# A change to a kernel

A Trainium2 kernel in raw Bass. Each change is traced through the code before it is run; then its result is given, and at the end why.

## The inputs

From the reference program:

~~~python
kernel_name = 'mk_dlrm_tower_d1_rec_r8_303dd6'
~~~

The reference program's inputs, by name, type and shape:

~~~text
dense_ctx: float32 [1024, 16]
ids: int32 [1024, 32]
tbl_0: float32 [12500, 64]
tbl_1: float32 [125000, 64]
tbl_2: float32 [1000, 64]
tbl_3: float32 [12500, 64]
tbl_4: float32 [12500, 64]
tbl_5: float32 [125000, 64]
tbl_6: float32 [12500, 64]
tbl_7: float32 [125000, 64]
tbl_8: float32 [1000, 64]
tbl_9: float32 [1000, 64]
tbl_10: float32 [1000, 64]
tbl_11: float32 [1000, 64]
tbl_12: float32 [1250, 64]
tbl_13: float32 [1000, 64]
tbl_14: float32 [1250, 64]
tbl_15: float32 [12500, 64]
tbl_16: float32 [1250, 64]
tbl_17: float32 [1000, 64]
tbl_18: float32 [12500, 64]
tbl_19: float32 [1250, 64]
tbl_20: float32 [12500, 64]
tbl_21: float32 [12500, 64]
tbl_22: float32 [1250, 64]
tbl_23: float32 [1000, 64]
tbl_24: float32 [1250, 64]
tbl_25: float32 [1250, 64]
tbl_26: float32 [1000, 64]
tbl_27: float32 [1000, 64]
tbl_28: float32 [1000, 64]
tbl_29: float32 [1000, 64]
tbl_30: float32 [1000, 64]
tbl_31: float32 [1000, 64]
W_top1: float32 [512, 512]
b_top1: float32 [512]
W_top2: float32 [512, 256]
b_top2: float32 [256]
W_top3: float32 [256, 1]
L0_rec_kernel: float32 [64, 496, 64]
~~~

## The kernel

This version passes the check below.

~~~python
from contextlib import ExitStack
import numpy as np
import concourse.bass as bass
from concourse import mybir
F32 = mybir.dt.float32
I32 = mybir.dt.int32
ALU = mybir.AluOpType
ACT = mybir.ActivationFunctionType
AX_X = mybir.AxisListType.X
P = 128
FIELDS = 32
EMBED = 64
BATCH = 1024
DENSE = 16
HID1, HID2 = 512, 256
TILES = BATCH // P
PAIRS = FIELDS * (FIELDS - 1) // 2
HALVES = 2
SLOTS = 8
BANK = SLOTS * EMBED
GROUPS = 4
GROUP = FIELDS // GROUPS
GROUP_PAIRS = GROUP // 2
def full(m, c):
    return [(m, SLOTS * c, SLOTS, 0)]
def ragged(a):
    m, i = GROUP_PAIRS * a, SLOTS * a
    return [(m + 1, i, 3, 0), (m + 2, i, 5, 3)], [(m, i, 1, 0), (m + 3, i, 7, 1)]
def plan_blocks():
    order = ["SS", "STSTSS", "TSTSTSTSTS", "TSTTSTTSTTSTTS"]
    blocks = []
    for a in range(GROUPS):
        x, y = ragged(a)
        fulls = [full(GROUP_PAIRS * a + d, c) for d in range(GROUP_PAIRS) for c in range(a)]
        turned = [fulls.pop(0) for _ in range(order[a].count("T"))]
        straight = [x, *fulls, y]
        blocks += [(turned.pop(0), True) if kind == "T" else (straight.pop(0), False) for kind in order[a]]
    return blocks
PLAN = plan_blocks()
BLOCKS = [b for b, _ in PLAN]
TURNED = [t for _, t in PLAN]
NB = len(BLOCKS)
NT = sum(TURNED)
NS = NB - NT
T_INDEX = [sum(TURNED[:n]) for n in range(NB)]
S_INDEX = [n - T_INDEX[n] for n in range(NB)]
TURNED_AT = [n for n in range(NB) if TURNED[n]]
GROUP_OF = [max(m for m, _, _, _ in b) // GROUP_PAIRS for b in BLOCKS]
FIRST = [GROUP_OF.index(g) for g in range(GROUPS)]
LOW = SLOTS // 2
ON_DVE = 4
USLOTS = 3
SRING = 5
TRING = 10
EMBS = 3
def places(n):
    out = []
    for half in range(HALVES):
        for m, i0, w, at in BLOCKS[n]:
            out += [(half * SLOTS + at + d, i0 + d, 2 * m + half) for d in range(w) if i0 + d < 2 * m + half]
    return out
def act_slots(n):
    return [s for s, _, _ in places(n) if s < HALVES * SLOTS - ON_DVE]
ACT_COLUMN = [sum(len(act_slots(k)) for k in range(n) if not TURNED[k]) for n in range(NB)]
ON_ACT = sum(len(act_slots(n)) for n in range(NB) if not TURNED[n])
STRAIGHT = ON_ACT + NS * ON_DVE
S_CHUNKS = (STRAIGHT + DENSE) // P
T_CHUNKS = NT * HALVES * SLOTS // P
CHUNKS = S_CHUNKS + T_CHUNKS
QUAD = 32
SUMS = P // 2
assert (STRAIGHT + DENSE) % P == 0 and (NT * HALVES * SLOTS) % P == 0 and CHUNKS == 4
assert FIRST == sorted(FIRST)
def sum_place(g):
    return g // SUMS, QUAD * (g % (P // QUAD)), g % SUMS // (P // QUAD)
def pair_row(i, j):
    return i * (2 * FIELDS - i - 1) // 2 + j - i - 1
def w1_rows():
    straight = [n for n in range(NB) if not TURNED[n]]
    rows = [pair_row(i, j) for n in straight for s, i, j in places(n) if s in act_slots(n)]
    rows += [pair_row(i, j) for n in straight for s, i, j in places(n) if s not in act_slots(n)]
    rows += range(PAIRS, PAIRS + DENSE)
    rows += [None] * (T_CHUNKS * P)
    for n in range(NB):
        if TURNED[n]:
            (m, i0, _, _), = BLOCKS[n]
            for half in range(HALVES):
                for d in range(SLOTS):
                    chunk, quad, place = sum_place((T_INDEX[n] * HALVES + half) * LOW + d // 2)
                    rows[(S_CHUNKS + chunk) * P + quad + 2 * place + d % 2] = pair_row(i0 + d, 2 * m + half)
    return rows
K_PER_LOAD = 2
CHUNK = NT // T_CHUNKS
HALF = CHUNK // 2
LATE_SUMS_AT = (0, 2)
MLP_AT = {5: "spread", 8: "hidden1", 11: "hidden2", 13: "logit"}
SUMS_AT = (20, 22)
TURN_AT = {24: 0, 26: 1, 28: 2, 30: 3}
def bank_steps():
    steps = []
    for t in range(TILES):
        for n in range(NB):
            if t == 0 and n in FIRST:
                steps.append((f"turn{FIRST.index(n)}", 0))
            if t > 0 and n == LATE_SUMS_AT[1]:
                steps.append(("sums1", t - 1))
            if t > 0 and n in MLP_AT:
                steps.append((MLP_AT[n], t - 1))
            if n == SUMS_AT[1]:
                steps.append(("sums0", t))
            if t + 1 < TILES and n in TURN_AT:
                steps.append((f"turn{TURN_AT[n]}", t + 1))
    return steps + [(step, TILES - 1) for step in ("sums1", *MLP_AT.values())]
BANK_STEP = {step: at for at, step in enumerate(bank_steps())}
READY = {step: at for at, step in enumerate((s for s in bank_steps() if "sums" not in s[0]), 1)}
def build(nc, ids, tables, k_pairs, dense, w1, b1, w2, b2, w3, ident, pick, out):
    with ExitStack() as ctx:
        def sb(name, shape, dt=F32):
            return ctx.enter_context(nc.sbuf_tensor(name, shape, dt))
        def sem(name):
            return ctx.enter_context(nc.semaphore(name))
        k_sb = sb("k_sb", [P, NB * BANK])
        emb = [sb(f"emb{u}", [P, FIELDS * EMBED]) for u in range(EMBS)]
        emb_t = [sb(f"emb_t{u}", [P, FIELDS // 2, P]) for u in range(2)]
        prod_s = [sb(f"prod_s{s}", [P, HALVES * BANK]) for s in range(SRING)]
        prod_t = [sb(f"prod_t{s}", [P, HALVES * BANK]) for s in range(TRING)]
        h0 = [sb(f"h0_{t}", [P, STRAIGHT + DENSE]) for t in range(TILES)]
        h0_t = sb("h0_t", [P, 4, P])
        h1_t = sb("h1_t", [P, 4, P])
        h2_t = sb("h2_t", [P, 2, P])
        y_row = sb("y_row", [1, BATCH])
        w1_sb = sb("w1_sb", [P, 4, HID1])
        w2_sb = sb("w2_sb", [P, 4, HID2])
        w3_sb = sb("w3_sb", [P, 2])
        b1_sb = sb("b1_sb", [P, 4])
        b2_sb = sb("b2_sb", [P, 2])
        id_sb = sb("id_sb", [P, P])
        pick_sb = sb("pick_sb", [P, 62])
        ids_sb = sb("ids_sb", [P, TILES, FIELDS], I32)
        u_ps = [ctx.enter_context(nc.psum_tensor(f"u_ps{s}", [P, HALVES * BANK], F32)) for s in range(USLOTS)]
        side_ps = ctx.enter_context(nc.psum_tensor("side_ps", [P, 4, P], F32))
        acc_ps = ctx.enter_context(nc.psum_tensor("acc_ps", [P, 2, 2 * P], F32))
        ids_loaded = sem("ids_loaded")
        id_loaded = sem("id_loaded")
        weights_loaded = sem("weights_loaded")
        dense_loaded = sem("dense_loaded")
        gathered = [[sem(f"gathered{b}_{g}") for g in range(GROUPS)] for b in range(EMBS)]
        k_loaded = [sem(f"k_loaded{c}") for c in range(NB // K_PER_LOAD)]
        u_ready = sem("u_ready")
        multiplied = sem("multiplied")
        summed_v = sem("summed_v")
        summed_a = sem("summed_a")
        acc_copied = sem("acc_copied")
        picked = sem("picked")
        side_ready = sem("side_ready")
        side_copied = sem("side_copied")
        stored = sem("stored")
        block = ctx.enter_context(nc.Block())
        @block.gpsimd
        def _(pool):
            pool.wait_ge(ids_loaded, 16)
            for t in range(TILES):
                if t >= EMBS:
                    pool.wait_ge(multiplied, (t - EMBS + 1) * NB)
                for f in range(FIELDS):
                    nc.gpsimd.indirect_dma_start(
                        emb[t % EMBS][:, f * EMBED:(f + 1) * EMBED], None, tables[f],
                        bass.IndirectOffsetOnAxis(ap=ids_sb[:, t, f:f + 1], axis=0),
                    ).then_inc(gathered[t % EMBS][f // GROUP], 16)
        @block.sync
        def _(sp):
            sp.dma_start(ids_sb[:], ids.rearrange("(t p) f -> p t f", p=P)).then_inc(ids_loaded, 16)
            sp.dma_start(id_sb[:], ident).then_inc(id_loaded, 16)
            for c in range(NB // K_PER_LOAD):
                cols = slice(c * K_PER_LOAD * BANK, (c + 1) * K_PER_LOAD * BANK)
                sp.dma_start(k_sb[:, cols], k_pairs[:, cols]).then_inc(k_loaded[c], 16)
                if c == 3:
                    sp.dma_start(pick_sb[:], pick).then_inc(id_loaded, 16)
            for t in range(TILES):
                sp.dma_start(h0[t][:, STRAIGHT:], dense[bass.ts(t, P), :]).then_inc(dense_loaded, 16)
            sp.dma_start(w1_sb[:], w1.rearrange("(c p) n -> p c n", p=P)).then_inc(weights_loaded, 16)
            sp.dma_start(w2_sb[:], w2.rearrange("(c p) n -> p c n", p=P)).then_inc(weights_loaded, 16)
            sp.dma_start(w3_sb[:], w3).then_inc(weights_loaded, 16)
            sp.dma_start(b1_sb[:], b1).then_inc(weights_loaded, 16)
            sp.dma_start(b2_sb[:], b2).then_inc(weights_loaded, 16)
            for t in range(TILES):
                sp.wait_ge(side_copied, BANK_STEP["logit", t] + 1)
                sp.dma_start(out[:, bass.ts(t, P)], y_row[:, bass.ts(t, P)]).then_inc(stored, 16)
            sp.wait_ge(stored, 16 * TILES)
        @block.scalar
        def _(act):
            def copy_turned(t, g):
                act.wait_ge(side_ready, READY[f"turn{g}", t])
                if t >= 2:
                    act.wait_ge(multiplied, (t - 1) * NB)
                nc.scalar.activation(emb_t[t % 2][:, g * GROUP_PAIRS:(g + 1) * GROUP_PAIRS], side_ps[:], ACT.Copy,
                                     ).then_inc(side_copied, 1)
            def sum_block(t, n):
                act.wait_ge(multiplied, t * NB + n + 1)
                product = prod_s[(t * NS + S_INDEX[n]) % SRING]
                for at, s in enumerate(act_slots(n)):
                    slot = product[:, s * EMBED:(s + 1) * EMBED]
                    column = ACT_COLUMN[n] + at
                    last = nc.scalar.activation(slot, slot, ACT.Copy, accum_out=acc_ps[:, t % 2, column:column + 1])
                last.then_inc(summed_a, 1)
            def copy_acc(t):
                act.wait_ge(summed_a, (t + 1) * NS)
                nc.scalar.activation(h0[t][:, :ON_ACT], acc_ps[:, t % 2, :ON_ACT], ACT.Copy).then_inc(acc_copied, 1)
            def copy_sums(t, chunk):
                act.wait_ge(picked, t * NT + (chunk + 1) * CHUNK)
                nc.scalar.activation(h0_t[:, S_CHUNKS + chunk], side_ps[:, 0], ACT.Copy).then_inc(side_copied, 1)
            def mlp_step(t, step):
                act.wait_ge(side_ready, READY[step, t])
                if step == "spread":
                    last = nc.scalar.activation(h0_t[:, :S_CHUNKS], side_ps[:, :S_CHUNKS], ACT.Copy)
                elif step == "hidden1":
                    for m in range(4):
                        last = nc.scalar.activation(h1_t[:, m], side_ps[:, m], ACT.Relu, bias=b1_sb[:, m:m + 1])
                elif step == "hidden2":
                    for m in range(2):
                        last = nc.scalar.activation(h2_t[:, m], side_ps[:, m], ACT.Relu, bias=b2_sb[:, m:m + 1])
                else:
                    last = nc.scalar.activation(y_row[:, bass.ts(t, P)], side_ps[0:1, 0], ACT.Copy)
                last.then_inc(side_copied, 1)
            for t in range(TILES):
                if t == 1:
                    act.wait_ge(weights_loaded, 80)
                for n in range(NB):
                    if t == 0 and n in FIRST:
                        copy_turned(0, FIRST.index(n))
                    if t > 0 and n == 1:
                        copy_acc(t - 1)
                    if t > 0 and n == LATE_SUMS_AT[1]:
                        copy_sums(t - 1, 1)
                    if t > 0 and n in MLP_AT:
                        mlp_step(t - 1, MLP_AT[n])
                    if n == SUMS_AT[1]:
                        copy_sums(t, 0)
                    if t + 1 < TILES and n in TURN_AT:
                        copy_turned(t + 1, TURN_AT[n])
                    if not TURNED[n]:
                        sum_block(t, n)
            copy_acc(TILES - 1)
            copy_sums(TILES - 1, 1)
            for step in MLP_AT.values():
                mlp_step(TILES - 1, step)
        @block.vector
        def _(dve):
            def multiply(t, n):
                dve.wait_ge(u_ready, t * NB + n + 1)
                u = u_ps[(t * NB + n) % USLOTS][:].rearrange("p (h x) -> p h x", h=HALVES)
                if TURNED[n]:
                    at = t * NT + T_INDEX[n]
                    if at >= TRING:
                        dve.wait_ge(picked, at - TRING + 1)
                    (_, i0, _, _), = BLOCKS[n]
                    low = emb_t[t % 2][:, i0 // 2:i0 // 2 + LOW, :].rearrange("p k b -> p (k b)")
                    last = nc.vector.tensor_tensor(
                        prod_t[at % TRING][:].rearrange("p (h x) -> p h x", h=HALVES), u,
                        low.unsqueeze(1).to_broadcast([P, HALVES, BANK]), ALU.mult)
                else:
                    at = t * NS + S_INDEX[n]
                    if at >= SRING:
                        dve.wait_ge(summed_a, at - SRING + 1)
                        dve.wait_ge(summed_v, at - SRING + 1)
                    product = prod_s[at % SRING][:].rearrange("p (h x) -> p h x", h=HALVES)
                    for _, i0, w, s in BLOCKS[n]:
                        cols = slice(s * EMBED, (s + w) * EMBED)
                        low = emb[t % EMBS][:, i0 * EMBED:(i0 + w) * EMBED]
                        last = nc.vector.tensor_tensor(
                            product[:, :, cols], u[:, :, cols],
                            low.unsqueeze(1).to_broadcast([P, HALVES, w * EMBED]), ALU.mult)
                last.then_inc(multiplied, 1)
            def sum_block(t, n):
                dve.wait_ge(multiplied, t * NB + n + 1)
                product = prod_s[(t * NS + S_INDEX[n]) % SRING]
                cols = slice((HALVES * SLOTS - ON_DVE) * EMBED, HALVES * SLOTS * EMBED)
                column = ON_ACT + S_INDEX[n] * ON_DVE
                nc.vector.tensor_reduce(h0[t][:, column:column + ON_DVE],
                                        product[:, cols].rearrange("p (n e) -> p n e", e=EMBED), AX_X, ALU.add,
                                        ).then_inc(summed_v, 1)
            for t in range(TILES):
                for n in range(NB):
                    multiply(t, n)
                    if n > 0 and not TURNED[n - 1]:
                        sum_block(t, n - 1)
                if not TURNED[NB - 1]:
                    sum_block(t, NB - 1)
        @block.tensor
        def _(pe):
            def side_free(step, t):
                if BANK_STEP[step, t] > 0:
                    pe.wait_ge(side_copied, BANK_STEP[step, t])
            def turn_group(t, g):
                pe.wait_ge(gathered[t % EMBS][g], 16 * GROUP * (t // EMBS + 1))
                side_free(f"turn{g}", t)
                for d in range(GROUP_PAIRS):
                    m = GROUP_PAIRS * g + d
                    last = nc.tensor.transpose(side_ps[:, d], emb[t % EMBS][:, 2 * m * EMBED:(2 * m + 2) * EMBED],
                                               id_sb[:])
                last.then_inc(side_ready, 1)
            def block_u(t, n):
                at = t * NB + n
                pe.wait_ge(side_copied, BANK_STEP[f"turn{GROUP_OF[n]}", t] + 1)
                if at >= USLOTS:
                    pe.wait_ge(multiplied, at - USLOTS + 1)
                if t == 0:
                    pe.wait_ge(k_loaded[n // K_PER_LOAD], 16)
                u = u_ps[at % USLOTS]
                for m, _, w, s in BLOCKS[n]:
                    if TURNED[n]:
                        for d in range(LOW):
                            for half in range(HALVES):
                                rows = slice(half * EMBED, (half + 1) * EMBED)
                                last = nc.tensor.matmul(
                                    u[:, half * BANK + d * P:half * BANK + (d + 1) * P],
                                    k_sb[rows, n * BANK + d * P:n * BANK + (d + 1) * P],
                                    emb_t[t % 2][rows, m], start=True, stop=True)
                        continue
                    for half in range(HALVES):
                        rows = slice(half * EMBED, (half + 1) * EMBED)
                        last = nc.tensor.matmul(
                            u[:, half * BANK + s * EMBED:half * BANK + (s + w) * EMBED],
                            emb_t[t % 2][rows, m],
                            k_sb[rows, n * BANK + s * EMBED:n * BANK + (s + w) * EMBED], start=True, stop=True)
                last.then_inc(u_ready, 1)
            def pick_sums(t, chunk, half):
                if half == 0:
                    side_free(f"sums{chunk}", t)
                for b in range(half * HALF, (half + 1) * HALF):
                    at = t * NT + chunk * CHUNK + b
                    pe.wait_ge(multiplied, t * NB + TURNED_AT[chunk * CHUNK + b] + 1)
                    for d in range(HALVES * LOW):
                        _, quad, place = sum_place(b * HALVES * LOW + d)
                        last = nc.tensor.matmul(side_ps[quad:quad + QUAD, 0],
                                                pick_sb[:, 30 - 2 * place:62 - 2 * place],
                                                prod_t[at % TRING][:, d * P:(d + 1) * P],
                                                start=(place == 0), stop=(place == QUAD // 2 - 1))
                    last.then_inc(picked, 1)
            def mlp_step(t, step):
                side_free(step, t)
                if step == "spread":
                    pe.wait_ge(summed_v, (t + 1) * NS)
                    pe.wait_ge(acc_copied, t + 1)
                    for c in range(S_CHUNKS):
                        last = nc.tensor.transpose(side_ps[:, c], h0[t][:, c * P:(c + 1) * P], id_sb[:])
                elif step == "hidden1":
                    for m in range(4):
                        for c in range(4):
                            last = nc.tensor.matmul(side_ps[:, m], w1_sb[:, c, m * P:(m + 1) * P], h0_t[:, c],
                                                    start=(c == 0), stop=(c == 3))
                elif step == "hidden2":
                    for m in range(2):
                        for c in range(4):
                            last = nc.tensor.matmul(side_ps[:, m], w2_sb[:, c, m * P:(m + 1) * P], h1_t[:, c],
                                                    start=(c == 0), stop=(c == 3))
                else:
                    for c in range(2):
                        last = nc.tensor.matmul(side_ps[0:1, 0], w3_sb[:, c:c + 1], h2_t[:, c],
                                                start=(c == 0), stop=(c == 1))
                last.then_inc(side_ready, 1)
            pe.wait_ge(id_loaded, 32)
            for t in range(TILES):
                if t == 1:
                    pe.wait_ge(weights_loaded, 80)
                    pe.wait_ge(dense_loaded, 16 * TILES)
                for n in range(NB):
                    if t == 0 and n in FIRST:
                        turn_group(0, FIRST.index(n))
                    block_u(t, n)
                    if t > 0 and n in LATE_SUMS_AT:
                        pick_sums(t - 1, 1, LATE_SUMS_AT.index(n))
                    if t > 0 and n in MLP_AT:
                        mlp_step(t - 1, MLP_AT[n])
                    if n in SUMS_AT:
                        pick_sums(t, 0, SUMS_AT.index(n))
                    if t + 1 < TILES and n in TURN_AT:
                        turn_group(t + 1, TURN_AT[n])
            for half in range(2):
                pick_sums(TILES - 1, 1, half)
            for step in MLP_AT.values():
                mlp_step(TILES - 1, step)
def by_partition(v):
    return np.ascontiguousarray(np.asarray(v).reshape(-1, P).T)
def k_by_block(k):
    order = np.full((HALVES, NB, SLOTS), PAIRS)
    for n in range(NB):
        for s, i, j in places(n):
            order[s // SLOTS, n, s % SLOTS] = pair_row(i, j)
    padded = np.concatenate([k, np.zeros((EMBED, 1, EMBED), k.dtype)], axis=1)
    return np.concatenate([padded[:, order[half].reshape(-1)].reshape(EMBED, -1) for half in range(HALVES)])
def kernel(**inputs):
    import concourse.bacc as bacc
    from concourse.bass_utils import run_bass_kernel_spmd
    pick = np.zeros((P, 62), np.float32)
    pick[:EMBED, 30] = 1
    pick[EMBED:, 31] = 1
    arrays = {
        "ids": np.asarray(inputs["ids"]),
        "k_pairs": np.ascontiguousarray(k_by_block(np.asarray(inputs["L0_rec_kernel"]))),
        "dense": np.asarray(inputs["dense_ctx"]),
        "w1": np.asarray(inputs["W_top1"])[w1_rows()],
        "b1": by_partition(inputs["b_top1"]),
        "w2": np.asarray(inputs["W_top2"]),
        "b2": by_partition(inputs["b_top2"]),
        "w3": by_partition(inputs["W_top3"]),
        "ident": np.eye(P, dtype=np.float32),
        "pick": pick,
    }
    for f in range(FIELDS):
        arrays[f"tbl_{f}"] = np.asarray(inputs[f"tbl_{f}"])
    nc = bacc.Bacc("TRN2", target_bir_lowering=False, num_devices=1)
    ap = {n: nc.dram_tensor(n, a.shape, mybir.dt.from_np(a.dtype), kind="ExternalInput").ap()
          for n, a in arrays.items()}
    out = nc.dram_tensor("out", (1, BATCH), F32, kind="ExternalOutput").ap()
    build(nc, ap["ids"], [ap[f"tbl_{f}"] for f in range(FIELDS)], ap["k_pairs"], ap["dense"],
          ap["w1"], ap["b1"], ap["w2"], ap["b2"], ap["w3"], ap["ident"], ap["pick"], out)
    r = run_bass_kernel_spmd(nc, [arrays], core_ids=[0])
    return r.results[0]["out"].reshape(BATCH, 1)
~~~

## The check

Each version is built for the chip and then run in the instruction-level simulator with its race detector on. The run must end, and the outputs must be finite and agree with the reference within bounds. A version can fail by a data race, a semaphore race, a deadlock, NaN or inf, wrong values, a read of memory that it has not written, or a refusal by the build. The simulator fills memory that was never written with NaN and refuses most reads of bytes that still belong to an earlier tile.

## Change 1, to the kernel above

~~~diff
--- before.py
+++ after.py
@@ -27,14 +27,13 @@
     m, i = GROUP_PAIRS * a, SLOTS * a
     return [(m + 1, i, 3, 0), (m + 2, i, 5, 3)], [(m, i, 1, 0), (m + 3, i, 7, 1)]
 def plan_blocks():
-    order = ["SS", "STSTSS", "TSTSTSTSTS", "TSTTSTTSTTSTTS"]
+    order = ["SS", "TSSTSS", "TSTTSTSTSS", "TSTTSTSTTSTTTS"]
     blocks = []
     for a in range(GROUPS):
         x, y = ragged(a)
         fulls = [full(GROUP_PAIRS * a + d, c) for d in range(GROUP_PAIRS) for c in range(a)]
-        turned = [fulls.pop(0) for _ in range(order[a].count("T"))]
-        straight = [x, *fulls, y]
-        blocks += [(turned.pop(0), True) if kind == "T" else (straight.pop(0), False) for kind in order[a]]
+        blocks += zip([*fulls[:2 * a], x, *fulls[2 * a:], y], [kind == "T" for kind in order[a]], strict=True)
+    assert all(len(b) == 1 and b[0][2] == SLOTS for b, turned in blocks if turned)
     return blocks
 PLAN = plan_blocks()
 BLOCKS = [b for b, _ in PLAN]
@@ -45,13 +44,15 @@
 T_INDEX = [sum(TURNED[:n]) for n in range(NB)]
 S_INDEX = [n - T_INDEX[n] for n in range(NB)]
 TURNED_AT = [n for n in range(NB) if TURNED[n]]
-GROUP_OF = [max(m for m, _, _, _ in b) // GROUP_PAIRS for b in BLOCKS]
-FIRST = [GROUP_OF.index(g) for g in range(GROUPS)]
+FIRST_PARTS = [(0, 4), (4, 6), (6, 8), (8, 10), (10, 12), (12, 14), (14, 16)]
+PARTS = [(0, 8), (8, 16)]
+PART_OF = [next(p for p, (_, stop) in enumerate(FIRST_PARTS) if max(m for m, _, _, _ in b) < stop) for b in BLOCKS]
+FIRST = [PART_OF.index(p) for p in range(len(FIRST_PARTS))]
 LOW = SLOTS // 2
 ON_DVE = 4
 USLOTS = 3
 SRING = 5
-TRING = 10
+TRING = 11
 EMBS = 3
 def places(n):
     out = []
@@ -70,49 +71,47 @@
 QUAD = 32
 SUMS = P // 2
 assert (STRAIGHT + DENSE) % P == 0 and (NT * HALVES * SLOTS) % P == 0 and CHUNKS == 4
-assert FIRST == sorted(FIRST)
+assert PART_OF == sorted(PART_OF)
 def sum_place(g):
     return g // SUMS, QUAD * (g % (P // QUAD)), g % SUMS // (P // QUAD)
 def pair_row(i, j):
     return i * (2 * FIELDS - i - 1) // 2 + j - i - 1
 def w1_rows():
-    straight = [n for n in range(NB) if not TURNED[n]]
-    rows = [pair_row(i, j) for n in straight for s, i, j in places(n) if s in act_slots(n)]
-    rows += [pair_row(i, j) for n in straight for s, i, j in places(n) if s not in act_slots(n)]
-    rows += range(PAIRS, PAIRS + DENSE)
-    rows += [None] * (T_CHUNKS * P)
+    rows = [None] * (T_CHUNKS * P)
     for n in range(NB):
         if TURNED[n]:
             (m, i0, _, _), = BLOCKS[n]
             for half in range(HALVES):
                 for d in range(SLOTS):
                     chunk, quad, place = sum_place((T_INDEX[n] * HALVES + half) * LOW + d // 2)
-                    rows[(S_CHUNKS + chunk) * P + quad + 2 * place + d % 2] = pair_row(i0 + d, 2 * m + half)
-    return rows
+                    rows[chunk * P + quad + 2 * place + d % 2] = pair_row(i0 + d, 2 * m + half)
+    straight = [n for n in range(NB) if not TURNED[n]]
+    rows += [pair_row(i, j) for n in straight for s, i, j in places(n) if s in act_slots(n)]
+    rows += [pair_row(i, j) for n in straight for s, i, j in places(n) if s not in act_slots(n)]
+    return rows + list(range(PAIRS, PAIRS + DENSE))
 K_PER_LOAD = 2
-CHUNK = NT // T_CHUNKS
-HALF = CHUNK // 2
-LATE_SUMS_AT = (0, 2)
-MLP_AT = {5: "spread", 8: "hidden1", 11: "hidden2", 13: "logit"}
-SUMS_AT = (20, 22)
-TURN_AT = {24: 0, 26: 1, 28: 2, 30: 3}
-def bank_steps():
-    steps = []
+K_WITH_PART = [4, 6, 8, 10, 12, 14, 16]
+TURN_AT = {24: 0, 28: 1}
+def slot_uses():
+    uses = []
     for t in range(TILES):
         for n in range(NB):
             if t == 0 and n in FIRST:
-                steps.append((f"turn{FIRST.index(n)}", 0))
-            if t > 0 and n == LATE_SUMS_AT[1]:
-                steps.append(("sums1", t - 1))
-            if t > 0 and n in MLP_AT:
-                steps.append((MLP_AT[n], t - 1))
-            if n == SUMS_AT[1]:
-                steps.append(("sums0", t))
+                uses.append(("turn", 0, FIRST.index(n)))
+            uses.append(("u", t, n))
             if t + 1 < TILES and n in TURN_AT:
-                steps.append((f"turn{TURN_AT[n]}", t + 1))
-    return steps + [(step, TILES - 1) for step in ("sums1", *MLP_AT.values())]
-BANK_STEP = {step: at for at, step in enumerate(bank_steps())}
-READY = {step: at for at, step in enumerate((s for s in bank_steps() if "sums" not in s[0]), 1)}
+                uses.append(("turn", t + 1, TURN_AT[n]))
+    return uses
+SLOT_USE = {use: at for at, use in enumerate(slot_uses())}
+TURNS = {use: at for at, use in enumerate((u for u in slot_uses() if u[0] == "turn"), 1)}
+def used(t, n):
+    return SLOT_USE["u", t, n] + 1
+def turned_by(t, n):
+    return TURNS["turn", t, PART_OF[n] if t == 0 else PARTS_BY[n]]
+PARTS_BY = [0 if max(m for m, _, _, _ in b) < PARTS[0][1] else 1 for b in BLOCKS]
+CHUNK = NT // T_CHUNKS
+SPREAD_AT, HIDDEN1_AT, HIDDEN2_AT, SUMS_AT = 6, 10, 14, 21
+STEPS = 4
 def build(nc, ids, tables, k_pairs, dense, w1, b1, w2, b2, w3, ident, pick, out):
     with ExitStack() as ctx:
         def sb(name, shape, dt=F32):
@@ -125,7 +124,7 @@
         prod_s = [sb(f"prod_s{s}", [P, HALVES * BANK]) for s in range(SRING)]
         prod_t = [sb(f"prod_t{s}", [P, HALVES * BANK]) for s in range(TRING)]
         h0 = [sb(f"h0_{t}", [P, STRAIGHT + DENSE]) for t in range(TILES)]
-        h0_t = sb("h0_t", [P, 4, P])
+        h0_t = sb("h0_t", [P, CHUNKS, P])
         h1_t = sb("h1_t", [P, 4, P])
         h2_t = sb("h2_t", [P, 2, P])
         y_row = sb("y_row", [1, BATCH])
@@ -140,42 +139,62 @@
         u_ps = [ctx.enter_context(nc.psum_tensor(f"u_ps{s}", [P, HALVES * BANK], F32)) for s in range(USLOTS)]
         side_ps = ctx.enter_context(nc.psum_tensor("side_ps", [P, 4, P], F32))
         acc_ps = ctx.enter_context(nc.psum_tensor("acc_ps", [P, 2, 2 * P], F32))
+        first_ids_loaded = sem("first_ids_loaded")
         ids_loaded = sem("ids_loaded")
         id_loaded = sem("id_loaded")
+        pick_loaded = sem("pick_loaded")
         weights_loaded = sem("weights_loaded")
         dense_loaded = sem("dense_loaded")
-        gathered = [[sem(f"gathered{b}_{g}") for g in range(GROUPS)] for b in range(EMBS)]
+        first_gathered = [sem(f"first_gathered{p}") for p in range(len(FIRST_PARTS))]
+        gathered = [[sem(f"gathered{b}_{p}") for p in range(len(PARTS))] for b in range(EMBS)]
         k_loaded = [sem(f"k_loaded{c}") for c in range(NB // K_PER_LOAD)]
-        u_ready = sem("u_ready")
-        multiplied = sem("multiplied")
+        slot_filled = sem("slot_filled")
+        slot_emptied = sem("slot_emptied")
+        turned = sem("turned")
         summed_v = sem("summed_v")
         summed_a = sem("summed_a")
         acc_copied = sem("acc_copied")
         picked = sem("picked")
-        side_ready = sem("side_ready")
+        mlp_mm = sem("mlp_mm")
+        logit_mm = sem("logit_mm")
         side_copied = sem("side_copied")
+        y_copied = sem("y_copied")
         stored = sem("stored")
         block = ctx.enter_context(nc.Block())
         @block.gpsimd
         def _(pool):
-            pool.wait_ge(ids_loaded, 16)
-            for t in range(TILES):
+            pool.wait_ge(first_ids_loaded, 16)
+            for t in range(TILES):
+                if t == 1:
+                    pool.wait_ge(ids_loaded, 16)
                 if t >= EMBS:
-                    pool.wait_ge(multiplied, (t - EMBS + 1) * NB)
+                    pool.wait_ge(slot_emptied, used(t - EMBS, NB - 1))
                 for f in range(FIELDS):
+                    if t == 0:
+                        part = next(p for p, (_, stop) in enumerate(FIRST_PARTS) if f < 2 * stop)
+                        arrived = first_gathered[part]
+                    else:
+                        arrived = gathered[t % EMBS][f // (2 * PARTS[0][1])]
                     nc.gpsimd.indirect_dma_start(
                         emb[t % EMBS][:, f * EMBED:(f + 1) * EMBED], None, tables[f],
                         bass.IndirectOffsetOnAxis(ap=ids_sb[:, t, f:f + 1], axis=0),
-                    ).then_inc(gathered[t % EMBS][f // GROUP], 16)
+                    ).then_inc(arrived, 16)
         @block.sync
         def _(sp):
-            sp.dma_start(ids_sb[:], ids.rearrange("(t p) f -> p t f", p=P)).then_inc(ids_loaded, 16)
+            by_tile = ids.rearrange("(t p) f -> p t f", p=P)
+            sp.dma_start(ids_sb[:, 0], by_tile[:, 0]).then_inc(first_ids_loaded, 16)
             sp.dma_start(id_sb[:], ident).then_inc(id_loaded, 16)
-            for c in range(NB // K_PER_LOAD):
-                cols = slice(c * K_PER_LOAD * BANK, (c + 1) * K_PER_LOAD * BANK)
-                sp.dma_start(k_sb[:, cols], k_pairs[:, cols]).then_inc(k_loaded[c], 16)
-                if c == 3:
-                    sp.dma_start(pick_sb[:], pick).then_inc(id_loaded, 16)
+            sp.dma_start(ids_sb[:, 1:], by_tile[:, 1:]).then_inc(ids_loaded, 16)
+            c = 0
+            for p, stop in enumerate(K_WITH_PART):
+                while c < stop:
+                    if c == 1 or (c > 1 and c == K_WITH_PART[p - 1]):
+                        first, last = FIRST_PARTS[p]
+                        sp.wait_ge(first_gathered[p], 16 * 2 * (last - first))
+                    cols = slice(c * K_PER_LOAD * BANK, (c + 1) * K_PER_LOAD * BANK)
+                    sp.dma_start(k_sb[:, cols], k_pairs[:, cols]).then_inc(k_loaded[c], 16)
+                    c += 1
+            sp.dma_start(pick_sb[:], pick).then_inc(pick_loaded, 16)
             for t in range(TILES):
                 sp.dma_start(h0[t][:, STRAIGHT:], dense[bass.ts(t, P), :]).then_inc(dense_loaded, 16)
             sp.dma_start(w1_sb[:], w1.rearrange("(c p) n -> p c n", p=P)).then_inc(weights_loaded, 16)
@@ -184,19 +203,13 @@
             sp.dma_start(b1_sb[:], b1).then_inc(weights_loaded, 16)
             sp.dma_start(b2_sb[:], b2).then_inc(weights_loaded, 16)
             for t in range(TILES):
-                sp.wait_ge(side_copied, BANK_STEP["logit", t] + 1)
+                sp.wait_ge(y_copied, t + 1)
                 sp.dma_start(out[:, bass.ts(t, P)], y_row[:, bass.ts(t, P)]).then_inc(stored, 16)
             sp.wait_ge(stored, 16 * TILES)
         @block.scalar
         def _(act):
-            def copy_turned(t, g):
-                act.wait_ge(side_ready, READY[f"turn{g}", t])
-                if t >= 2:
-                    act.wait_ge(multiplied, (t - 1) * NB)
-                nc.scalar.activation(emb_t[t % 2][:, g * GROUP_PAIRS:(g + 1) * GROUP_PAIRS], side_ps[:], ACT.Copy,
-                                     ).then_inc(side_copied, 1)
             def sum_block(t, n):
-                act.wait_ge(multiplied, t * NB + n + 1)
+                act.wait_ge(slot_emptied, used(t, n))
                 product = prod_s[(t * NS + S_INDEX[n]) % SRING]
                 for at, s in enumerate(act_slots(n)):
                     slot = product[:, s * EMBED:(s + 1) * EMBED]
@@ -206,49 +219,61 @@
             def copy_acc(t):
                 act.wait_ge(summed_a, (t + 1) * NS)
                 nc.scalar.activation(h0[t][:, :ON_ACT], acc_ps[:, t % 2, :ON_ACT], ACT.Copy).then_inc(acc_copied, 1)
-            def copy_sums(t, chunk):
-                act.wait_ge(picked, t * NT + (chunk + 1) * CHUNK)
-                nc.scalar.activation(h0_t[:, S_CHUNKS + chunk], side_ps[:, 0], ACT.Copy).then_inc(side_copied, 1)
-            def mlp_step(t, step):
-                act.wait_ge(side_ready, READY[step, t])
-                if step == "spread":
-                    last = nc.scalar.activation(h0_t[:, :S_CHUNKS], side_ps[:, :S_CHUNKS], ACT.Copy)
-                elif step == "hidden1":
-                    for m in range(4):
-                        last = nc.scalar.activation(h1_t[:, m], side_ps[:, m], ACT.Relu, bias=b1_sb[:, m:m + 1])
-                elif step == "hidden2":
-                    for m in range(2):
-                        last = nc.scalar.activation(h2_t[:, m], side_ps[:, m], ACT.Relu, bias=b2_sb[:, m:m + 1])
-                else:
-                    last = nc.scalar.activation(y_row[:, bass.ts(t, P)], side_ps[0:1, 0], ACT.Copy)
+            def copy_first_sums(t):
+                act.wait_ge(picked, t * NT + CHUNK)
+                nc.scalar.activation(h0_t[:, 0], side_ps[:, 0], ACT.Copy).then_inc(side_copied, 1)
+            def copy_spread(t):
+                act.wait_ge(mlp_mm, 3 * t + 1)
+                nc.scalar.activation(h0_t[:, 1:], side_ps[:, :3], ACT.Copy).then_inc(side_copied, 1)
+            def hidden1(t):
+                act.wait_ge(mlp_mm, 3 * t + 2)
+                for m in range(4):
+                    last = nc.scalar.activation(h1_t[:, m], side_ps[:, m], ACT.Relu, bias=b1_sb[:, m:m + 1])
                 last.then_inc(side_copied, 1)
+            def hidden2(t):
+                act.wait_ge(mlp_mm, 3 * t + 3)
+                for m in range(2):
+                    last = nc.scalar.activation(h2_t[:, m], side_ps[:, m], ACT.Relu, bias=b2_sb[:, m:m + 1])
+                last.then_inc(side_copied, 1)
+            def copy_logit(t):
+                act.wait_ge(logit_mm, t + 1)
+                nc.scalar.activation(y_row[:, bass.ts(t, P)], side_ps[0:1, 1], ACT.Copy).then_inc(y_copied, 1)
             for t in range(TILES):
                 if t == 1:
                     act.wait_ge(weights_loaded, 80)
                 for n in range(NB):
-                    if t == 0 and n in FIRST:
-                        copy_turned(0, FIRST.index(n))
-                    if t > 0 and n == 1:
-                        copy_acc(t - 1)
-                    if t > 0 and n == LATE_SUMS_AT[1]:
-                        copy_sums(t - 1, 1)
-                    if t > 0 and n in MLP_AT:
-                        mlp_step(t - 1, MLP_AT[n])
-                    if n == SUMS_AT[1]:
-                        copy_sums(t, 0)
-                    if t + 1 < TILES and n in TURN_AT:
-                        copy_turned(t + 1, TURN_AT[n])
                     if not TURNED[n]:
                         sum_block(t, n)
+                    if t > 0 and n == 0:
+                        copy_acc(t - 1)
+                    if t > 0 and n == SPREAD_AT:
+                        copy_spread(t - 1)
+                    if t > 0 and n == HIDDEN1_AT:
+                        hidden1(t - 1)
+                    if t > 0 and n == HIDDEN2_AT:
+                        hidden2(t - 1)
+                    if n == SUMS_AT:
+                        if t > 0:
+                            copy_logit(t - 1)
+                        copy_first_sums(t)
             copy_acc(TILES - 1)
-            copy_sums(TILES - 1, 1)
-            for step in MLP_AT.values():
-                mlp_step(TILES - 1, step)
+            copy_spread(TILES - 1)
+            hidden1(TILES - 1)
+            hidden2(TILES - 1)
+            copy_logit(TILES - 1)
         @block.vector
         def _(dve):
+            def copy_turned(t, part):
+                at = SLOT_USE["turn", t, part]
+                dve.wait_ge(slot_filled, at + 1)
+                first, last = FIRST_PARTS[part] if t == 0 else PARTS[part]
+                turned_half = u_ps[at % USLOTS][:].rearrange("p (h m b) -> p m h b", h=HALVES, b=P // 2)
+                nc.vector.tensor_copy(emb_t[t % 2][:, first:last, :].rearrange("p m (h b) -> p m h b", h=HALVES),
+                                      turned_half[:, :last - first]).then_inc(slot_emptied, 1)
             def multiply(t, n):
-                dve.wait_ge(u_ready, t * NB + n + 1)
-                u = u_ps[(t * NB + n) % USLOTS][:].rearrange("p (h x) -> p h x", h=HALVES)
+                at = SLOT_USE["u", t, n]
+                dve.wait_ge(slot_filled, at + 1)
+                u = u_ps[at % USLOTS][:].rearrange("p (h x) -> p h x", h=HALVES)
                 if TURNED[n]:
                     at = t * NT + T_INDEX[n]
                     if at >= TRING:
@@ -270,9 +295,9 @@
                         last = nc.vector.tensor_tensor(
                             product[:, :, cols], u[:, :, cols],
                             low.unsqueeze(1).to_broadcast([P, HALVES, w * EMBED]), ALU.mult)
-                last.then_inc(multiplied, 1)
+                last.then_inc(slot_emptied, 1)
             def sum_block(t, n):
-                dve.wait_ge(multiplied, t * NB + n + 1)
+                dve.wait_ge(slot_emptied, used(t, n))
                 product = prod_s[(t * NS + S_INDEX[n]) % SRING]
                 cols = slice((HALVES * SLOTS - ON_DVE) * EMBED, HALVES * SLOTS * EMBED)
                 column = ON_ACT + S_INDEX[n] * ON_DVE
@@ -281,32 +306,43 @@
                                         ).then_inc(summed_v, 1)
             for t in range(TILES):
                 for n in range(NB):
+                    if t == 0 and n in FIRST:
+                        copy_turned(0, FIRST.index(n))
                     multiply(t, n)
+                    if t + 1 < TILES and n in TURN_AT:
+                        copy_turned(t + 1, TURN_AT[n])
                     if n > 0 and not TURNED[n - 1]:
                         sum_block(t, n - 1)
                 if not TURNED[NB - 1]:
                     sum_block(t, NB - 1)
         @block.tensor
         def _(pe):
-            def side_free(step, t):
-                if BANK_STEP[step, t] > 0:
-                    pe.wait_ge(side_copied, BANK_STEP[step, t])
-            def turn_group(t, g):
-                pe.wait_ge(gathered[t % EMBS][g], 16 * GROUP * (t // EMBS + 1))
-                side_free(f"turn{g}", t)
-                for d in range(GROUP_PAIRS):
-                    m = GROUP_PAIRS * g + d
-                    last = nc.tensor.transpose(side_ps[:, d], emb[t % EMBS][:, 2 * m * EMBED:(2 * m + 2) * EMBED],
-                                               id_sb[:])
-                last.then_inc(side_ready, 1)
+            def slot_free(at):
+                if at >= USLOTS:
+                    pe.wait_ge(slot_emptied, at - USLOTS + 1)
+                return u_ps[at % USLOTS]
+            def turn_part(t, part):
+                if t == 0:
+                    first, last = FIRST_PARTS[part]
+                    pe.wait_ge(first_gathered[part], 16 * 2 * (last - first))
+                else:
+                    first, last = PARTS[part]
+                    fills = t // EMBS if t % EMBS == 0 else t // EMBS + 1
+                    pe.wait_ge(gathered[t % EMBS][part], 16 * 2 * (last - first) * fills)
+                u = slot_free(SLOT_USE["turn", t, part])
+                for m in range(first, last):
+                    for half in range(HALVES):
+                        rows = slice(half * P // 2, (half + 1) * P // 2)
+                        at = half * BANK + (m - first) * P // 2
+                        done = nc.tensor.transpose(u[:, at:at + P // 2],
+                                                   emb[t % EMBS][rows, 2 * m * EMBED:(2 * m + 2) * EMBED],
+                                                   id_sb[rows, rows])
+                done.then_inc(slot_filled, 1)
             def block_u(t, n):
-                at = t * NB + n
-                pe.wait_ge(side_copied, BANK_STEP[f"turn{GROUP_OF[n]}", t] + 1)
-                if at >= USLOTS:
-                    pe.wait_ge(multiplied, at - USLOTS + 1)
+                pe.wait_ge(slot_emptied, SLOT_USE["turn", t, PART_OF[n] if t == 0 else PARTS_BY[n]] + 1)
+                u = slot_free(SLOT_USE["u", t, n])
                 if t == 0:
                     pe.wait_ge(k_loaded[n // K_PER_LOAD], 16)
-                u = u_ps[at % USLOTS]
                 for m, _, w, s in BLOCKS[n]:
                     if TURNED[n]:
                         for d in range(LOW):
@@ -323,13 +359,11 @@
                             u[:, half * BANK + s * EMBED:half * BANK + (s + w) * EMBED],
                             emb_t[t % 2][rows, m],
                             k_sb[rows, n * BANK + s * EMBED:n * BANK + (s + w) * EMBED], start=True, stop=True)
-                last.then_inc(u_ready, 1)
-            def pick_sums(t, chunk, half):
-                if half == 0:
-                    side_free(f"sums{chunk}", t)
-                for b in range(half * HALF, (half + 1) * HALF):
+                last.then_inc(slot_filled, 1)
+            def pick_sums(t, chunk):
+                for b in range(CHUNK):
                     at = t * NT + chunk * CHUNK + b
-                    pe.wait_ge(multiplied, t * NB + TURNED_AT[chunk * CHUNK + b] + 1)
+                    pe.wait_ge(slot_emptied, used(t, TURNED_AT[chunk * CHUNK + b]))
                     for d in range(HALVES * LOW):
                         _, quad, place = sum_place(b * HALVES * LOW + d)
                         last = nc.tensor.matmul(side_ps[quad:quad + QUAD, 0],
@@ -337,49 +371,61 @@
                                                 prod_t[at % TRING][:, d * P:(d + 1) * P],
                                                 start=(place == 0), stop=(place == QUAD // 2 - 1))
                     last.then_inc(picked, 1)
-            def mlp_step(t, step):
-                side_free(step, t)
-                if step == "spread":
-                    pe.wait_ge(summed_v, (t + 1) * NS)
-                    pe.wait_ge(acc_copied, t + 1)
-                    for c in range(S_CHUNKS):
-                        last = nc.tensor.transpose(side_ps[:, c], h0[t][:, c * P:(c + 1) * P], id_sb[:])
-                elif step == "hidden1":
-                    for m in range(4):
-                        for c in range(4):
-                            last = nc.tensor.matmul(side_ps[:, m], w1_sb[:, c, m * P:(m + 1) * P], h0_t[:, c],
-                                                    start=(c == 0), stop=(c == 3))
-                elif step == "hidden2":
-                    for m in range(2):
-                        for c in range(4):
-                            last = nc.tensor.matmul(side_ps[:, m], w2_sb[:, c, m * P:(m + 1) * P], h1_t[:, c],
-                                                    start=(c == 0), stop=(c == 3))
-                else:
-                    for c in range(2):
-                        last = nc.tensor.matmul(side_ps[0:1, 0], w3_sb[:, c:c + 1], h2_t[:, c],
-                                                start=(c == 0), stop=(c == 1))
-                last.then_inc(side_ready, 1)
-            pe.wait_ge(id_loaded, 32)
+            def spread(t):
+                pe.wait_ge(side_copied, STEPS * t + 1)
+                pick_sums(t, 1)
+                pe.wait_ge(summed_v, (t + 1) * NS)
+                pe.wait_ge(acc_copied, t + 1)
+                for c in range(S_CHUNKS):
+                    last = nc.tensor.transpose(side_ps[:, 1 + c], h0[t][:, c * P:(c + 1) * P], id_sb[:])
+                last.then_inc(mlp_mm, 1)
+            def hidden1(t):
+                pe.wait_ge(side_copied, STEPS * t + 2)
+                for m in range(4):
+                    for c in range(4):
+                        last = nc.tensor.matmul(side_ps[:, m], w1_sb[:, c, m * P:(m + 1) * P], h0_t[:, c],
+                                                start=(c == 0), stop=(c == 3))
+                last.then_inc(mlp_mm, 1)
+            def hidden2(t):
+                pe.wait_ge(side_copied, STEPS * t + 3)
+                for m in range(2):
+                    for c in range(4):
+                        last = nc.tensor.matmul(side_ps[:, m], w2_sb[:, c, m * P:(m + 1) * P], h1_t[:, c],
+                                                start=(c == 0), stop=(c == 3))
+                last.then_inc(mlp_mm, 1)
+            def logit(t):
+                pe.wait_ge(side_copied, STEPS * t + 4)
+                for c in range(2):
+                    last = nc.tensor.matmul(side_ps[0:1, 1], w3_sb[:, c:c + 1], h2_t[:, c],
+                                            start=(c == 0), stop=(c == 1))
+                last.then_inc(logit_mm, 1)
+            pe.wait_ge(id_loaded, 16)
             for t in range(TILES):
                 if t == 1:
                     pe.wait_ge(weights_loaded, 80)
                     pe.wait_ge(dense_loaded, 16 * TILES)
                 for n in range(NB):
                     if t == 0 and n in FIRST:
-                        turn_group(0, FIRST.index(n))
+                        turn_part(0, FIRST.index(n))
                     block_u(t, n)
-                    if t > 0 and n in LATE_SUMS_AT:
-                        pick_sums(t - 1, 1, LATE_SUMS_AT.index(n))
-                    if t > 0 and n in MLP_AT:
-                        mlp_step(t - 1, MLP_AT[n])
-                    if n in SUMS_AT:
-                        pick_sums(t, 0, SUMS_AT.index(n))
+                    if t > 0 and n == SPREAD_AT:
+                        spread(t - 1)
+                    if t > 0 and n == HIDDEN1_AT:
+                        hidden1(t - 1)
+                    if t > 0 and n == HIDDEN2_AT:
+                        hidden2(t - 1)
+                    if n == SUMS_AT:
+                        if t > 0:
+                            logit(t - 1)
+                        else:
+                            pe.wait_ge(pick_loaded, 16)
+                        pick_sums(t, 0)
                     if t + 1 < TILES and n in TURN_AT:
-                        turn_group(t + 1, TURN_AT[n])
-            for half in range(2):
-                pick_sums(TILES - 1, 1, half)
-            for step in MLP_AT.values():
-                mlp_step(TILES - 1, step)
+                        turn_part(t + 1, TURN_AT[n])
+            spread(TILES - 1)
+            hidden1(TILES - 1)
+            hidden2(TILES - 1)
+            logit(TILES - 1)
 def by_partition(v):
     return np.ascontiguousarray(np.asarray(v).reshape(-1, P).T)
 def k_by_block(k):
~~~

### Trace

1. Hunks in order.
- plan_blocks: new order strings and zip; TURNED, T_INDEX and S_INDEX change.
- FIRST_PARTS/PARTS/PART_OF replace groups; TRING goes from 10 to 11.
- w1_rows puts turned rows first. slot_uses/SLOT_USE replace bank_steps.
- h0_t takes CHUNKS. New semaphores: slot_filled, slot_emptied, first_gathered, mlp_mm, logit_mm, y_copied and others.
- Pool and SP: split ids load, k loads paced by gathers, pick loaded last.
- ACT: side_ps copies become copy_first_sums, copy_spread, hidden1, hidden2, copy_logit.
- DVE: copy_turned from u_ps into emb_t.
- PE: turn_part into u_ps in 64-row halves; spread, hidden1, hidden2, logit, and pick_sums without side_free.

2. Does the plan stay consistent? Block counts are 2+6+10+14=32, and T counts are 0+2+5+9=16. The ragged x sits at index 2a: index 2 of "TSSTSS" is S, index 4 of "TSTTSTSTSS" is S, index 6 of the last string is S. Each y is last and S. Straight outputs are 240, plus 16 dense gives 256, as the assert demands. TURNED_AT = 2,5,8,10,11,13,15,18,20,21,23,25,26,28,29,30. PART_OF is sorted and FIRST = [0,2,4,8,12,18,24].

3. Do w1 rows match h0_t? `copy_first_sums` fills h0_t[:,0], and `copy_spread` fills 1..3 from side 0 (sums chunk 1) and sides 1,2 (straight transposes). The rows list runs chunk 0, chunk 1, straight, dense. They agree.

4. Does SBUF hold? k 65536, emb 24576, emb_t 16384, prod_s 20480, prod_t 45056, h0 8192, h0_t/h1_t/h2_t 5120, y_row 4096, w1/w2 12288, small ones 1816: 203544 bytes, against about 208 KiB (212992). It fits. PSUM is 3 × 2 banks + side + acc = 8 banks, unchanged.

5. Can the loads stall? SP issues both ids loads before its first wait at c=1 (`first_gathered[0]` ≥ 128). Later waits fall at c=4,6,...,14 on parts 1..6 with 64 each. The gathers need only first_ids_loaded for tile 0, so nothing circles. The two ids loads write disjoint columns. Counts for t≥1: 256 per part per fill. Buffer 0 skips tile 0, so t=3 expects one fill and t=6 two; buffers 1 and 2 use t//3+1. Correct. A refill waits for `used(t - EMBS, NB - 1)`, later than all reads of that emb.

6. Are the half transposes legal, and do they land properly? The input is [64,128], the identity `id_sb[rows, rows]` is [64,64] on the same partitions, and the output is [128,64]. The row tiles at 0 and 64 differ; the Trainium skill's PSUM page says different row tiles must not write one bank together. Half 0 writes at 0.., half 1 at 512.., separate banks, in turn_part and block_u alike. Eight m values fill 8×64=512 columns. copy_turned reads (h m b) as m h b and writes emb_t[m, h*64+b]; the layout matches.

7. Is emb_t ordered? DVE writes it and increments slot_emptied. block_u waits for that turn's use + 1, then fills its slot, and multiply waits for the fill. DVE's own read of emb_t therefore follows through PE. The double buffer's earlier readers, tile t-1's matmuls and multiplies, precede the turn at n=24 of tile t. For use 0, slot 0: turn fills, DVE empties (1), block_u(0,0) waits ≥1 and uses slot 1. No cycle.

8. Can TRING deadlock? PE picks chunk 0 after block 21 and chunk 1 after block 6 of the next tile. Before the tile t pick, picked=16t; index 9 (n=21) needs 16t-1. Before the next spread, picked=16t+8; index 1 at n=5 of t+1 needs 16t+17-10=16t+7. Both are met. The ACT waits at 6, 10, 14, 21 depend on PE steps issued after the same block number, and from ACT those blocks need only earlier steps. No cycle.

9. Is side_ps handed over safely? Per tile, side_copied counts first sums (4t+1), spread (4t+2), hidden1 (4t+3), hidden2 (4t+4). spread waits 4t+1, hidden1 4t+2, hidden2 4t+3, logit 4t+4. Each PE writer up to logit follows the previous ACT read of the bank.

10. What orders the steps after logit? On PE at n=21, t>0: `logit(t - 1)` writes side_ps[0:1, 1] and increments logit_mm; the next line is `pick_sums(t, 0)`, writing `side_ps[quad:quad + QUAD, 0]` for quads 0..96. Its only wait is `slot_emptied` at used(t, 2), ..., used(t, 18). ACT's `copy_logit` waits `logit_mm` and reads side_ps[0:1, 1].

Does anything make PE wait for that read? y_copied is awaited only by SP (`sp.wait_ge(y_copied, t + 1)`). slot_emptied comes from DVE, whose multiplies hang on ACT only through summed_a of earlier blocks, not copy_logit. So nothing orders the pick after the read.

The bytes differ (columns 128..255 against 0..127), but side_ps is [P,4,128] fp32 = 2 KiB, a single bank, and partition 0 lies in quadrant 0. The skill's PSUM page says a TensorE write and a ScalarE read of one bank and quadrant at once collide, disjoint columns included, and it is not arbitrated. At t=1, the blocks up to 18 are mostly multiplied when PE reaches block 21, so the 64 pick matmuls start right behind logit while ACT wakes on the same completion. The same holds at t=2..7.

11. Remaining places. The final tile has no pick after logit. acc_ps is touched by ACT alone. copy_first_sums waits for picked t*16+8, and the next side write waits for its increment. The pick accumulation groups stay contiguous per quadrant, so no start flag breaks them. The unused `turned` semaphore is harmless.

12. Weighing: build, space, layout and progress close. The open fault is PE's pick_sums(t, 0) writing the side bank beside ACT's copy_logit(t-1), first at tile 1, with no wait on y_copied. Since the addresses are disjoint, values would probably agree if the bank conflict were not checked; but the race check counts it. Forecast: a data race in the form of a PSUM bank conflict.

Verdict before the run: it fails with a data race (chance of passing: 17 in 100).

### Result

The version failed with a data race.

~~~text
PsumBankConflict: PSUM bank conflict (core 0): Activation READ(side_ps) and the earlier PE WRITE(side_ps) both use PSUM bank 6, partitions 0-31, and nothing orders them: the earlier instruction is PE instruction #573 and engine Activation is only synchronized with PE instructions through #512.
Prior Instruction I-4555 :  PE Matmult out=[dt.float32@side_ps_set:[[512, 32], [1, 128]]] in=[dt.float32@prod_t1_set+512:[[1024, 128], [1, 128]], dt.float32@pick_sb_set:[[62, 128], [1, 32]]] start_tensor_calc=False stop_tensor_calc=True tile_size=(128, 32) tile_position=(0, 0) 
Current Instruction I-1240 : ACT Activation wait:S[logit_mm]>=1 out=[dt.float32@y_row_set:[[1024, 1], [1, 128]]] in=[dt.float32@side_ps_set+128:[[512, 1], [1, 128]], 0, 1, 0] func=ActivationFunctionType.Copy  update:S[y_copied]++1
~~~

## Trying a fix

Step 10 found this fault. The message's `PE instruction #573` is a pick matmul of tile 1 on `prod_t1_set+512`; I-1240 is `copy_logit(0)`, waiting only for `S[logit_mm]>=1`, and PE's #512 is likely that logit. PE lacks a wait on `y_copied` before the pick.

~~~diff
--- before.py
+++ after.py
@@ -418,4 +418,5 @@
                         if t > 0:
                             logit(t - 1)
+                            pe.wait_ge(y_copied, t)
                         else:
                             pe.wait_ge(pick_loaded, 16)
~~~

`copy_logit(t - 1)` raises `y_copied` to t, so every pick at block 21 now follows that read. The new risk is a deadlock, but ACT needs only `logit_mm` and straight blocks up to 19, which PE has already filled. DVE reaches them with `picked` at 16t, above what the ring waits of the turned blocks before them need. The last tile has no later pick. What remains is a second fault that this message hid, which seems unlikely. Chance of passing: 88 in 100.

The patched version passed the check.

The run confirms that PE's wait on `y_copied` orders the tile 1 to 7 picks behind the logit copies; the patched version was not run on a chip. It cures the fault and gives up the overlap of those picks with `copy_logit`. The forecast's "ACT needs only `logit_mm` and straight blocks up to 19" is false: before `copy_logit(t - 1)`, ACT also waits on `mlp_mm`, last in `hidden2(t - 1)`. PE raises that count after block 14, ahead of the added wait, so the verdict stands. No other place needs mending.

## Why change 1 failed

The deciding rule is one bank × quadrant at a time for two engines, whatever columns they use; it comes from the Trainium skill's PSUM page. By that page, an overlap on a chip raises `PSUM_COLLISION` and mostly corrupts the read; not run. In the original kernel `side_free` made the pick wait on `side_copied`, which counted the logit copy.

The trace in hindsight. Step 10 decided it, with the right pair, tile and bank rule. Its "the blocks up to 18 are mostly multiplied when PE reaches block 21" can be made exact. Block 21 reuses block 18's slot, and its `slot_free` wait (`at - USLOTS + 1`) covers that use, so all of them are multiplied before block 21's matmuls. The pick's waits are therefore already met, and nothing delays it behind the logit.

Step 1's "pick loaded last" holds only against the ids, identity and k loads: SP issues the dense and weight loads after it, which changes nothing in the verdict.

Step 8's ring counts, 16t - 1 and 16t + 7, hold, and they also leave room for the added wait. The patched version's pass supports the layout, the gather counts and progress in the simulator, and no second fault showed.

To carry over. When a change replaces one chained counter on a shared PSUM bank by several semaphores, list the accesses to each bank and quadrant, reads and writes alike. For every two by different engines, find what orders them, directly or through a third engine, whatever columns the two use.
